# A change to a kernel

A Trainium2 kernel in raw Bass. Each change is traced through the code before it is run; then its result is given, and at the end why.

## The inputs

The reference program's inputs, by name, type and shape:

~~~text
L0_attn_x: float32 [8, 512, 128]
L0_attn_w_q: float32 [8, 8, 16]
L0_attn_w_k: float32 [8, 8, 16]
L0_attn_w_v: float32 [8, 8, 16]
L0_ffn_gate_w: float32 [128, 32]
L0_ffn_shared_gate_w: float32 [128, 256]
L0_ffn_shared_up_w: float32 [128, 256]
L0_ffn_shared_down_w: float32 [256, 128]
L0_ffn_routed_gate_w: float32 [32, 128, 256]
L0_ffn_routed_up_w: float32 [32, 128, 256]
L0_ffn_routed_down_w: float32 [32, 256, 128]
L0_c: float32 [8, 128]
L0_wmod: float32 [128, 768]
~~~

## The kernel

This version passes the check below. Parts that the changes do not touch are left out, as marked.

~~~python
from contextlib import ExitStack
import concourse.bass as bass
from concourse import mybir
F32 = mybir.dt.float32
BF16 = mybir.dt.bfloat16
I32 = mybir.dt.int32
ALU = mybir.AluOpType
ACT = mybir.ActivationFunctionType
AX = mybir.AxisListType
P = 128
D = 128
NB = 8
T = 512
TILES = T // P
HEADS = 16
HEAD_D = D // HEADS
E = 32
F = 256
FC = F // P
TOKENS = NB * T
BLOCKS = (TOKENS - E) // P + E
BLOCKS_PER_LOAD = 8
CAP = TOKENS + P
ROW = D + 1
GAMMA = float(D) ** -0.5
EPS = 1e-5
FLOOR = 0.25
C_ID, C_UP, C_MASK, C_HEAD = 0, P, 2 * P, 3 * P
C_COS = 4 * P
C_SIN = C_COS + TILES * D
C_REV = C_SIN + TILES * D // 2
C_ROW = C_REV + E
C_ALL = C_ROW + 1
class At:
    def __init__(self, k, i=None, period=4):
        self.k, self.i, self.period = k, i, period
    def __add__(self, n):
        return At(self.k + n, self.i, self.period)
    def count(self, per, extra):
        c = per * self.k + extra
        return c if self.i is None else self.i * (per * self.period) + c
    @property
    def number(self):
        return self.count(1, 0)
    def turn(self, ring, per=1, extra=0):
        c = per * (self.k // ring) + extra
        return c if self.i is None else self.i * (per * self.period // ring) + c
def uses_in_order():
    turned, products = [("n1", 0)], [(f"p{j}", 0) for j in range(TILES)]
    for b in range(NB + 2):
# ... lines 51 to 59 left out
        products += [("p3", b + 1)] * nxt
    return {use: n for n, use in enumerate(turned)}, {use: n for n, use in enumerate(products)}
T_USES, Q_USES = uses_in_order()
SORT_STEPS = 3 + (E.bit_length() - 1) + 6
def uses_of_bank(uses, bank):
    return len(range(bank, len(uses), 2))
def use_of(kind, b, uses=T_USES):
    n = uses[kind, b.k]
    return n % 2, n // 2
def product_of(kind, b):
    return use_of(kind, b, Q_USES)
def block_program(nc, x, w_q, w_k, w_v, gate_w, sg_w, su_w, sd_w, rg_w, ru_w, rd_w, c, wmod, table, sel, out):
    with ExitStack() as ctx:
        def sb(name, shape, dt=F32):
            return ctx.enter_context(nc.sbuf_tensor(name, shape, dt))
        def sem(name):
            return ctx.enter_context(nc.semaphore(name))
        bank = [ctx.enter_context(nc.psum_tensor(f"bank{n}", [P, 512], F32)) for n in range(8)]
        sorted_rows = nc.dram_tensor("sorted_rows", (E * CAP + P, ROW), F32).ap()
        routed_rows = nc.dram_tensor("routed_rows", (TOKENS, D), F32).ap()
        w_gu = sb("w_gu", [P, E, 2 * F])
        x_all = sb("x_all", [P, NB, TILES, D])
        xs_all = sb("xs_all", [P, NB, TILES, ROW])
        tab = sb("tab", [P, C_ALL])
# ... lines 84 to 98 left out
        HALF_DOWN = E // 2 * FC * D
# ... lines 100 to 103 left out
        def carver(part):
            at = [0]
            def carve(*shape):
                n = 1
                for size in shape:
                    n *= size
                piece = part[:, at[0]:at[0] + n]
                at[0] += n
                names = "abc"[:len(shape)]
                return piece.rearrange(f"p ({' '.join(names)}) -> p {' '.join(names)}", **dict(zip(names, shape)))
            return carve
# ... lines 115 to 141 left out
        rank_own = sb("rank_own", [P, TILES])
        c_cols = sb("c_cols", [P, NB])
        c_exp = sb("c_exp", [P, NB])
        c_den = sb("c_den", [P, NB])
        c_inv = sb("c_inv", [P, NB])
        c_silu = sb("c_silu", [P, NB])
        g_sign = sb("g_sign", [NB, 2 * D])
        g_abs = sb("g_abs", [NB, 2 * D])
        g_rows = sb("g_rows", [NB, 2 * D])
        n_pad = sb("n_pad", [P, E], I32)
        n_blocks = sb("n_blocks", [P, E], I32)
        PAD = E // 2
        ends = sb("ends", [P, 2, PAD + E])
        before_me = sb("before_me", [P, E])
        blocks_before = sb("blocks_before", [P, E])
        own_before = sb("own_before", [P, 1])
        expert_col = sb("expert_col", [P, 1])
        row_col = sb("row_col", [P, 1])
        expert_row = sb("expert_row", [1, P], I32)
        first_row = sb("first_row", [1, P], I32)
        blank_row = sb("blank_row", [1, E], I32)
        sh_tanh = sb("sh_tanh", [P, 2, T // 2])
        sh_silu = sb("sh_silu", [P, 2, T // 2])
        sh_act_t = sb("sh_act_t", [P, 2, FC, T // 2])
        sh_gated = sb("sh_gated", [P, TILES, D])
        carve = carver(xs_all[:, :, :, :].rearrange("p b j d -> p (b j d)"))
        rows_in = carve(4, ROW)
        rows_t = carve(2, P)
        r_silu = carve(2, F)
        r_act = carve(2, F)
        r_act_t = carve(2, FC, P)
        rows_out = carve(4, D)
        ids_out = sb("ids_out", [P, 4], I32)
        carve = carver(w_gu_flat[:, (E - 8) * 2 * F:])
        sel_all = carve(NB, P)
        sel_sb = sel_all[0:NB]
        wmod_sb = carve(6 * D)
        w_rep = carve(3, D)
        base_tiles = w_gu_flat[:, 0:NB * T].rearrange("p (b n) -> p b n", b=NB)
        ident = tab[:, C_ID:C_ID + P]
        cosines = tab[:, C_COS:C_SIN].rearrange("p (j d) -> p j d", j=TILES)
        sines = tab[:, C_SIN:C_REV].rearrange("p (j d) -> p j d", j=TILES)
        reversed_e = tab[:, C_REV:C_REV + E]
        row_number = tab[:, C_ROW:C_ROW + 1]
        x_tok = x.rearrange("b (j p) d -> p b j d", p=P)
        out_tok = out.rearrange("b (j p) d -> p b j d", p=P)
        routed_tok = routed_rows.rearrange("(b j p) d -> p b j d", p=P, j=TILES)
        s_table = sem("s_table")
        s_cond = sem("s_cond")
        s_weights = sem("s_weights")
        s_x = [sem("s_x_first"), sem("s_x_rest")]
        s_shared_w = sem("s_shared_w")
        s_routed_w = sem("s_routed_w")
        s_down_w = [sem(f"s_down_w{n}") for n in range(E // 8)]
        blank_made = sem("blank_made")
        spare_kept = sem("spare_kept")
        blank_kept = [sem(f"blank_kept{n}") for n in range(4)]
        ids_made = sem("ids_made")
        consts_made = sem("consts_made")
        CONSTS = 6
        pool_consts = sem("pool_consts")
        c_exp_done = sem("c_exp_done")
        c_step = sem("c_step")
        mod_full = sem("mod_full")
        mod_out = sem("mod_out")
        g_step = sem("g_step")
        G_STEPS = 5
        rows_full = sem("rows_full")
        rows_out_done = sem("rows_out_done")
        w_made = sem("w_made")
        wv_ready = sem("wv_ready")
        stat_done = sem("stat_done")
        aggr_done = sem("aggr_done")
        eps_done = sem("eps_done")
        rstd_done = sem("rstd_done")
        norm1_done = sem("norm1_done")
        norm2_done = sem("norm2_done")
        t_full = [sem("t_full0"), sem("t_full1")]
        t_out = [sem("t_out0"), sem("t_out1")]
        q_full = [sem("q_full0"), sem("q_full1")]
        q_out = [sem("q_out0"), sem("q_out1")]
        cos_done = sem("cos_done")
        sin_done = sem("sin_done")
        rot_done = sem("rot_done")
        s_full = sem("s_full")
        max_done = sem("max_done")
        exp_done = sem("exp_done")
        y_full = sem("y_full")
        inv_done = sem("inv_done")
        x2_done = sem("x2_done")
        r_full = sem("r_full")
        r_step = sem("r_step")
        top_done = sem("top_done")
        sig_exp = sem("sig_exp")
        score_done = sem("score_done")
        onehot_done = sem("onehot_done")
        rank_step = sem("rank_step")
        sort_step = sem("sort_step")
        pos_done = sem("pos_done")
        expert_full = sem("expert_full")
        expert_done = sem("expert_done")
        blank_rows_done = sem("blank_rows_done")
        tanh_done = sem("tanh_done")
        silu_done = sem("silu_done")
        gated = sem("gated")
        base_done = sem("base_done")
        scattered = sem("scattered")
        rows_in_s = [sem(f"rows_in_s{n}") for n in range(4)]
        ids_kept = sem("ids_kept")
        c_tfull = sem("c_tfull")
        c_tout = sem("c_tout")
        c_gfull = sem("c_gfull")
        c_silu_done = sem("c_silu_done")
        c_act = sem("c_act")
        c_afull = sem("c_afull")
        c_aout = sem("c_aout")
        c_dfull = sem("c_dfull")
        c_dout = sem("c_dout")
        unsorted = [sem(f"unsorted{n}") for n in range(4)]
        final_in = [sem(f"final_in{n}") for n in range(NB)]
        final_mul = sem("final_mul")
        final_done = sem("final_done")
        stored = sem("stored")
        BT = bank[0:2]
        BQ = bank[2:4]
        BS = bank[4:6]
        BY = bank[6]
        BR = bank[7]
        logits = BR[:, 0:TILES * E].rearrange("p (j e) -> p j e", e=E)
        R0 = 256
        rank_ps = BR[:, R0:R0 + (TILES + 1) * E].rearrange("p (j e) -> p j e", e=E)
        def batches(step):
            for k in range(-1, NB + 2):
                step(At(k))
        def blocks(eng, step):
            for k in range(-1, BLOCKS + 2):
                step(At(k))
        def in_range(b, n):
            return 0 <= b.k < n
        def layer_norm_turn(b, n):
            if n == 0:
                return b.k + 1 + max(0, b.k - 2)
            return min(b.k + 3, NB) + b.k + 1
        block = ctx.enter_context(nc.Block())
        @block.sync
        def _(sp):
            sp.dma_start(tab[:, :], table).then_inc(s_table, 16)
            sp.dma_start(x_all[:, 0], x_tok[:, 0]).then_inc(s_x[0], 16)
            sp.dma_start(sel_sb[:, :, :], sel).then_inc(s_cond, 16)
            sp.dma_start(wmod_sb[:, :], wmod).then_inc(s_cond, 16)
            sp.dma_start(c_cols[:, :], c.rearrange("b d -> d b"), allow_slow_non_contiguous=True).then_inc(s_cond, 16)
            for n, w in enumerate((w_q, w_k, w_v)):
                for q in range(HEAD_D):
                    sp.dma_start(w_rep[q * HEADS:(q + 1) * HEADS, n],
                                 w[q].rearrange("d h -> (d h)").unsqueeze(0).broadcast_to([HEADS, D])
                                 ).then_inc(s_weights, 16)
            sp.dma_start(w_router[:, :], gate_w).then_inc(s_weights, 16)
            for b in range(1, NB):
                sp.dma_start(x_all[:, b], x_tok[:, b]).then_inc(s_x[1], 16)
            sp.dma_start(w_sgu[:, 0], sg_w).then_inc(s_shared_w, 16)
            sp.dma_start(w_sgu[:, 1], su_w).then_inc(s_shared_w, 16)
            sp.dma_start(w_sd[:, :, :], sd_w.rearrange("(c p) n -> p c n", p=P)).then_inc(s_shared_w, 16)
            sp.wait_ge(blank_made, 2)
            sp.dma_start(sorted_rows[E * CAP:E * CAP + P, :], blank[:, :]).then_inc(spare_kept, 16)
            for e in range(0, E, 8):
                if e == E - 8:
                    sp.wait_ge(rows_full, NB // 2)
                    sp.wait_ge(w_made, 3)
                sp.dma_start(w_gu[:, e:e + 8, 0:F], rg_w[e:e + 8].rearrange("e p n -> p e n")).then_inc(s_routed_w, 16)
                sp.dma_start(w_gu[:, e:e + 8, F:2 * F], ru_w[e:e + 8].rearrange("e p n -> p e n")).then_inc(s_routed_w, 16)
            def load_down(e):
                sp.dma_start(w_down[:, e:e + 8], rd_w[e:e + 8].rearrange("e (c p) n -> p e c n", p=P)
                             ).then_inc(s_down_w[e // 8], 16)
            load_down(0)
            load_down(8)
            end = At(NB - 1)
            for half in range(2):
                bk, before = use_of(f"qk{half}", end)
                sp.wait_ge(t_full[bk], before + 1)
            bk, before = product_of("p3", end)
            sp.wait_ge(q_full[bk], before + 1)
            load_down(16)
            load_down(24)
            def row_starts(table, b, n, most):
                _, rows = nc.values_load_multi_w_load_instructions(
                    table[0:1, b:b + n] if b.__class__ is int else table[0:1, bass.ds(b, n)],
                    engines=[mybir.EngineType.SP], min_val=0, max_val=most,
                    skip_runtime_bounds_check_because="DVE makes them from counts of at most TOKENS rows in E experts")
                return rows
            def blanks(g):
                for row in row_starts(blank_row, g.count(4, 0), 4, E * CAP - P):
                    sp.dma_start(sorted_rows[bass.ds(row, P), :], blank[:, :]).then_inc(blank_kept[g.k % 4], 16)
            AHEAD = 2
            sp.wait_ge(blank_rows_done, 1)
            for k in range(AHEAD):
                blanks(At(k))
            sp.wait_ge(spare_kept, 16)
            sp.wait_ge(scattered, 16 * TILES * NB)
            sp.wait_ge(expert_done, 2)
            def load_rows(g):
                for n, row in enumerate(row_starts(first_row, g.count(4, 0), 4, E * CAP)):
                    if g.k >= 1:
                        sp.wait_ge(c_tfull, g.count(4, n - 3))
                        sp.wait_ge(ids_kept, g.count(4, n - 3))
                    if g.i is not None or 4 * g.k + n < BLOCKS:
                        sp.dma_start(rows_in[:, n], sorted_rows[bass.ds(row, P), :]).then_inc(rows_in_s[n], 16)
            def blanks_and_rows(g):
                if g.k + AHEAD < E // 4:
                    blanks(g + AHEAD)
                sp.wait_ge(blank_kept[g.k % 4], g.turn(4, 4 * 16, 4 * 16))
                load_rows(g)
# ... lines 353 to 363 left out
            for b in range(NB):
                sp.wait_ge(final_done, b + 1)
                sp.dma_start(out_tok[:, b], x_all[:, b]).then_inc(stored, 16)
            sp.wait_ge(stored, 16 * NB)
        @block.gpsimd
        def _(pool):
# ... lines 370 to 377 left out
            def rstd_of(b, n):
                pool.wait_ge(aggr_done, layer_norm_turn(b, n))
                nc.gpsimd.tensor_scalar(var_eps[:, n], mean_var[:, n, :, 1], EPS, None, ALU.add).then_inc(eps_done, 1)
                pool.wait_ge(eps_done, layer_norm_turn(b, n))
                nc.gpsimd.tensor_tensor(rstd[:, n], var_eps[:, n], minus_half[:, :], ALU.pow).then_inc(rstd_done, 1)
            def value_weights(b):
                if b.k >= 2:
                    bk, before = product_of("p3", b + -2)
                    pool.wait_ge(q_full[bk], before + 1)
                if b.k == 0:
                    pool.wait_ge(rows_out_done, 4)
                    pool.wait_ge(w_made, 4)
                nc.gpsimd.tensor_tensor(w_qkv[:, b.k % 2, 2 * D:3 * D], w_v_full[:, :],
                                        gate_rows[:, b.k, 0], ALU.mult).then_inc(wv_ready, 1)
            def rope(b, j):
                qk = qkv[:, b.k % 2, j, 0:2 * D].rearrange("p (q i two) -> p q i two", q=2, two=2)
                s = rope_s[:, j % 2].rearrange("p (q i two) -> p q i two", q=2, two=2)
                sine = sines[:, j].unsqueeze(1).broadcast_to([P, 2, D // 2])
                bk, before = product_of(f"p{j}", b)
                pool.wait_ge(q_out[bk], before + 1)
# ... lines 398 to 401 left out
                pool.wait_ge(sin_done, b.count(TILES, j + 1))
                pool.wait_ge(cos_done, b.count(TILES, j + 1))
                if b.k >= 1:
                    bk, before = use_of(f"qk{j // 2}", b + -1)
                    pool.wait_ge(t_full[bk], before + 1)
                r = rot[:, j].rearrange("p (q i two) -> p q i two", q=2, two=2)
                c_ = rope_c[:, j % 2].rearrange("p (q i two) -> p q i two", q=2, two=2)
                nc.gpsimd.tensor_tensor(r[:, :, :, 0], c_[:, :, :, 0], s[:, :, :, 0], ALU.subtract)
                nc.gpsimd.tensor_tensor(r[:, :, :, 1], c_[:, :, :, 1], s[:, :, :, 1], ALU.add).then_inc(rot_done, 1)
            def scatter(b, j):
                if j == 0:
                    bk, before = use_of("h2", b)
                    pool.wait_ge(t_out[bk], before + 1)
                    pool.wait_ge(pos_done, b.k + 1)
                nc.gpsimd.indirect_dma_start(
                    out=sorted_rows, out_offset=bass.IndirectOffsetOnAxis(ap=pos_all[:, b.k, j:j + 1], axis=0),
                    in_=xs_all[:, b.k, j], in_offset=None).then_inc(scattered, 16)
            def step(b):
                if in_range(b + 1, NB):
                    rstd_of(b + 1, 0)
                    value_weights(b + 1)
                if in_range(b + -1, NB):
                    rstd_of(b + -1, 1)
                for j in range(TILES):
                    if in_range(b + 1, NB):
                        rope(b + 1, j)
                    if in_range(b + -2, NB):
                        scatter(b + -2, j)
            pool.wait_ge(ids_made, 1)
            batches(step)
            def block_step(b):
                if in_range(b, BLOCKS):
                    r = b.k % 4
                    if b.k >= 4:
                        pool.wait_ge(unsorted[r], b.turn(4, 16, 0))
                    pool.wait_ge(rows_in_s[r], b.turn(4, 16, 16))
                    nc.gpsimd.tensor_copy(ids_out[:, r:r + 1], rows_in[:, r, D:ROW].bitcast(I32)).then_inc(ids_kept, 1)
                o = b + -2
                if in_range(o, BLOCKS):
                    r = o.k % 4
                    pool.wait_ge(ids_kept, o.count(1, 1))
                    pool.wait_ge(c_dout, o.count(1, 1))
                    nc.gpsimd.indirect_dma_start(
                        out=routed_rows, out_offset=bass.IndirectOffsetOnAxis(ap=ids_out[:, r:r + 1], axis=0),
                        in_=rows_out[:, r], in_offset=None, bounds_check=TOKENS - 1, oob_is_err=False).then_inc(unsorted[r], 16)
            blocks(nc.gpsimd, block_step)
        @block.tensor
        def _(pe):
            pe.wait_ge(s_cond, 48)
            pe.wait_ge(c_step, 3)
            for n, part in enumerate((0, 1, 3, 4)):
                nc.tensor.matmul(BR[:, n * NB:(n + 1) * NB], wmod_sb[:, part * D:(part + 1) * D], c_silu[:, :],
                                 start=True, stop=True)
            for n, part in enumerate((2, 5)):
                last = nc.tensor.matmul(BY[0:NB, n * D:(n + 1) * D], c_silu[:, :], wmod_sb[:, part * D:(part + 1) * D],
                                        start=True, stop=True)
            last.then_inc(mod_full, 1)
            pe.wait_ge(g_step, G_STEPS)
            for b in range(NB):
                last = nc.tensor.matmul(bank[b // 2][:, (b % 2) * 2 * D:(b % 2 + 1) * 2 * D], sel_sb[:, b], g_rows[:, :],
                                        start=True, stop=True)
                if b % 2:
                    last.then_inc(rows_full, 1)
            pe.wait_ge(rows_out_done, 4)
            pe.wait_ge(mod_out, 2)
            pe.wait_ge(consts_made, CONSTS)
            pe.wait_ge(w_made, 4)
            def bank_for(kind, b):
                bk, before = use_of(kind, b)
                if before:
                    pe.wait_ge(t_out[bk], before)
                return BT[bk], t_full[bk]
            def product_bank(kind, b):
                bk, before = product_of(kind, b)
                if before:
                    pe.wait_ge(q_out[bk], before)
                return BQ[bk], q_full[bk]
            def read_out(kind, b):
                bk, before = use_of(kind, b)
                pe.wait_ge(t_out[bk], before + 1)
            def normed_t(b):
                pe.wait_ge(norm1_done, b.count(1, 1))
                to, full = bank_for("n1", b)
                for j in range(TILES):
                    last = nc.tensor.transpose(to[:, j * P:(j + 1) * P], normed[:, b.k % 2, j], ident)
                last.then_inc(full, 1)
            def project(b, j):
                if j == 0:
                    read_out("n1", b)
                    pe.wait_ge(wv_ready, b.count(1, 1))
                to, full = product_bank(f"p{j}", b)
                nc.tensor.matmul(to[:, 0:3 * D], ht[:, b.k % 2, j * P:(j + 1) * P], w_qkv[:, b.k % 2],
                                 start=True, stop=True).then_inc(full, 1)
            def rotated_t(b, half):
                pe.wait_ge(rot_done, b.count(TILES, 2 * half + 2))
                to, full = bank_for(f"qk{half}", b)
                for q in range(2):
                    for j in range(2):
                        last = nc.tensor.transpose(to[:, (2 * q + j) * P:(2 * q + j + 1) * P],
                                                   rot[:, 2 * half + j, q * D:(q + 1) * D], ident)
                last.then_inc(full, 1)
            def scores(b, j):
                if j == 0:
                    read_out("qk0", b)
                    read_out("qk1", b)
                if not (b.k == 0 and j < 2):
                    pe.wait_ge(exp_done, b.count(TILES, j - 1))
                nc.tensor.matmul(BS[j % 2][:, 0:(j + 1) * P], qkt[:, 0, j * P:(j + 1) * P], qkt[:, 1, 0:(j + 1) * P],
                                 start=True, stop=True)
                nc.tensor.matmul(BS[j % 2][:, j * P:(j + 1) * P], ident_b[:, :], mask_b[:, :],
                                 start=False, stop=True, skip_group_check=True).then_inc(s_full, 1)
            def probs_turned(b, j):
                pe.wait_ge(exp_done, b.count(TILES, j + 1))
                to, full = bank_for(f"p{j}", b)
                for k in range(j + 1):
                    last = nc.tensor.transpose(to[:, k * P:(k + 1) * P], probs[:, j % 2, k * P:(k + 1) * P], ident)
                last.then_inc(full, 1)
            def values(b, j):
                read_out(f"p{j}", b)
                if j == 0 and b.k > 0:
                    pe.wait_ge(x2_done, b.count(1, 0))
                for k in range(j + 1):
                    last = nc.tensor.matmul(BY[:, j * D:(j + 1) * D], probs_t[:, j % 2, k],
                                            qkv[:, b.k % 2, k, 2 * D:3 * D], start=(k == 0), stop=(k == j))
                last.then_inc(y_full, 1)
            def second_t(b):
                pe.wait_ge(norm2_done, b.count(1, 1))
                to, full = bank_for("n2", b)
                for j in range(TILES):
                    last = nc.tensor.transpose(to[:, j * P:(j + 1) * P], normed2[:, j], ident)
                last.then_inc(full, 1)
            def route(b):
                read_out("n2", b)
                pe.wait_ge(rank_step, b.count(3, 0) if b.k else 1)
                for j in range(TILES):
                    last = nc.tensor.matmul(logits[:, j], ht2[:, b.k % 2, j * P:(j + 1) * P], w_router[:, :],
                                            start=True, stop=True)
                last.then_inc(r_full, 1)
            def rows_again(b):
                to, full = bank_for("h2", b)
                for j in range(TILES):
                    last = nc.tensor.transpose(to[:, j * P:(j + 1) * P], ht2[:, b.k % 2, j * P:(j + 1) * P], ident)
                last.then_inc(full, 1)
            def rank(b):
                pe.wait_ge(onehot_done, b.count(1, 1))
                nc.tensor.matmul(rank_ps, upper_b[:, :], onehot[:, b.k], start=True, stop=True)
                for j in range(TILES):
                    last = nc.tensor.matmul(rank_ps[:, j + 1:], ones_b[:, :],
                                            onehot[:, b.k, j:j + 1].broadcast_to([P, TILES - j, E]),
                                            start=False, stop=True, skip_group_check=True)
                last.then_inc(r_full, 1)
            def shared_up(b, n):
                half, ch = n // FC, n % FC
                if b.k == 0 and n == 0:
                    pe.wait_ge(s_shared_w, 48)
                to, full = product_bank(f"s{n}", b)
                for gu in range(2):
                    last = nc.tensor.matmul(to[:, gu * T // 2:(gu + 1) * T // 2], w_sgu[:, gu, ch * P:(ch + 1) * P],
                                            ht2[:, b.k % 2, half * T // 2:(half + 1) * T // 2], start=True, stop=True)
                last.then_inc(full, 1)
            def shared_down(b):
                for n in range(2 * FC):
                    bk, before = product_of(f"s{n}", b)
                    pe.wait_ge(q_out[bk], before + 1)
                to, full = product_bank("down", b)
                for j in range(TILES):
                    for ch in range(FC):
                        last = nc.tensor.matmul(to[:, j * D:(j + 1) * D],
                                                sh_act_t[:, j // 2, ch, (j % 2) * P:(j % 2 + 1) * P], w_sd[:, ch],
                                                start=(ch == 0), stop=(ch == FC - 1))
                last.then_inc(full, 1)
            def table_rows():
                pe.wait_ge(sort_step, SORT_STEPS)
                nc.tensor.matmul(BR[0:1, 0:P], expert_col[:, :], ident, start=True, stop=True)
                nc.tensor.matmul(BR[0:1, P:2 * P], row_col[:, :], ident, start=True, stop=True).then_inc(expert_full, 1)
            def step(b):
                now, nxt, prev = in_range(b, NB), in_range(b + 1, NB), in_range(b + -1, NB)
# ... lines 579 to 633 left out
            def rows_turned(b):
                pe.wait_ge(rows_in_s[b.k % 4], b.turn(4, 16, 16))
                if b.k >= 2:
                    pe.wait_ge(c_tout, b.count(1, -1))
                nc.tensor.transpose(bank[b.k % 2][:, 0:P], rows_in[:, b.k % 4, 0:D], ident).then_inc(c_tfull, 1)
            at = {}
            def experts_of(k):
                n = min(BLOCKS_PER_LOAD, BLOCKS - k)
                _, values = nc.values_load_multi_w_load_instructions(
                    expert_row[0:1, k:k + n], engines=[mybir.EngineType.PE], min_val=0, max_val=(E - 1) * FC * D,
                    skip_runtime_bounds_check_because="DVE counts at most E experts and takes the minimum with E - 1")
                for m, value in enumerate(values):
                    at[k + m] = value
            def expert_up(b):
                pe.wait_ge(c_tout, b.count(1, 1))
                if b.k >= 2:
                    pe.wait_ge(c_act, b.count(1, -1))
                nc.tensor.matmul(bank[2 + b.k % 2][:, :], rows_t[:, b.k % 2],
                                 w_gu_flat[:, bass.ds(at[b.k] * (2 * F // (FC * D)), 2 * F)], start=True, stop=True).then_inc(c_gfull, 1)
            def act_turned(b):
                pe.wait_ge(c_act, b.count(1, 1))
                if b.k >= 2:
                    pe.wait_ge(c_aout, b.count(1, -1))
                for ch in range(FC):
                    last = nc.tensor.transpose(bank[4 + b.k % 2][:, ch * P:(ch + 1) * P],
                                               r_act[:, b.k % 2, ch * P:(ch + 1) * P], ident)
                last.then_inc(c_afull, 1)
            def expert_down(b):
                pe.wait_ge(c_aout, b.count(1, 1))
                if b.k >= 2:
                    pe.wait_ge(c_dout, b.count(1, -1))
                for ch in range(FC):
                    last = nc.tensor.matmul(bank[6 + b.k % 2][:, 0:D], r_act_t[:, b.k % 2, ch],
                                            w_down_flat[:, bass.ds(at[b.k] + ch * D, D)],
                                            start=(ch == 0), stop=(ch == FC - 1))
                last.then_inc(c_dfull, 1)
            def block_step(b):
                if in_range(b + 1, BLOCKS):
                    rows_turned(b + 1)
                if in_range(b, BLOCKS):
                    if b.k % BLOCKS_PER_LOAD == 0:
                        experts_of(b.k)
                        if b.k < E:
                            pe.wait_ge(s_down_w[b.k // 8], 16)
                    expert_up(b)
                if in_range(b + -2, BLOCKS):
                    expert_down(b + -2)
                if in_range(b + -1, BLOCKS):
                    act_turned(b + -1)
            blocks(nc.tensor, block_step)
        @block.scalar
        def _(act):
            act.wait_ge(s_cond, 48)
            nc.scalar.activation(c_exp[:, :], c_cols[:, :], ACT.Exp, scale=-1.0).then_inc(c_exp_done, 1)
            for n in range(4):
                act.wait_ge(rows_full, n + 1)
                nc.scalar.copy(gate_rows[:, 2 * n:2 * n + 2].rearrange("p b g d -> p (b g d)"), bank[n][:, :]
                               ).then_inc(rows_out_done, 1)
            def full(kind, b):
                bk, before = use_of(kind, b)
                act.wait_ge(t_full[bk], before + 1)
                return BT[bk], t_out[bk]
            def rotated_out(b, half):
                frm, done = full(f"qk{half}", b)
                nc.scalar.copy(qkt[:, :, half * 2 * P:(half + 1) * 2 * P], frm[:, :].rearrange("p (q t) -> p q t", q=2)
                               ).then_inc(done, 1)
            def modulated_out(b, kind, dest, n):
                frm, done = full(kind, b)
                nc.scalar.activation(dest[:, b.k % 2], frm[:, :], ACT.Identity,
                                     bias=mod_cols[:, n, b.k:b.k + 1],
                                     scale=mod_cols[:, n + 1, b.k:b.k + 1]).then_inc(done, 1)
            def exponentials(b, j):
                act.wait_ge(max_done, b.count(TILES, j + 1))
                kind, of = (f"p{j - 2}", b) if j >= 2 else (f"p{j + 2}", b + -1)
                if of.k >= 0:
                    bk, before = use_of(kind, of)
                    act.wait_ge(t_full[bk], before + 1)
                nc.scalar.activation(probs[:, j % 2, 0:(j + 1) * P], BS[j % 2][:, 0:(j + 1) * P], ACT.Exp,
                                     bias=neg_max[:, j:j + 1], scale=1.0,
                                     accum_out=row_sum[:, b.k % 2, j:j + 1]).then_inc(exp_done, 1)
            def project_out(b, j):
                bk, before = product_of(f"p{j}", b)
                act.wait_ge(q_full[bk], before + 1)
                if j == 0 and b.k >= 2:
                    act.wait_ge(y_full, b.count(TILES, -TILES))
                nc.scalar.copy(qkv[:, b.k % 2, j], BQ[bk][:, 0:3 * D]).then_inc(q_out[bk], 1)
            def probs_out(b, j):
                frm, done = full(f"p{j}", b)
                act.wait_ge(y_full, b.count(TILES, j - 1))
                nc.scalar.copy(probs_t[:, j % 2, 0:j + 1], frm[:, 0:(j + 1) * P].rearrange("p (k t) -> p k t", t=P)
                               ).then_inc(done, 1)
            def second_out(b):
                if b.k >= 2:
                    bk, before = product_of("s3", b + -2)
                    act.wait_ge(q_full[bk], before + 1)
                modulated_out(b, "n2", ht2, 2)
            def sigmoid_exp(b):
                act.wait_ge(top_done, b.count(1, 1))
                nc.scalar.activation(top_exp[:, b.k % 2], top_logit[:, b.k % 2], ACT.Exp, scale=-1.0).then_inc(sig_exp, 1)
            def scaled_out(b):
                frm, done = full("h2", b)
                act.wait_ge(score_done, b.count(1, 1))
                for j in range(TILES):
                    last = nc.scalar.activation(xs_all[:, b.k, j, 0:D], frm[:, j * P:(j + 1) * P], ACT.Copy,
                                                scale=score[:, b.k % 2, j:j + 1])
                last.then_inc(done, 1)
            def shared_tanh(b, n):
                bk, before = product_of(f"s{n}", b)
                act.wait_ge(q_full[bk], before + 1)
                if b.k > 0 or n >= 2:
                    of, out_before = product_of(f"s{(n + 2) % 4}", b if n >= 2 else b + -1)
                    act.wait_ge(q_out[of], out_before + 1)
                nc.scalar.activation(sh_tanh[:, n % 2], BQ[bk][:, 0:T // 2], ACT.Tanh, scale=0.5).then_inc(tanh_done, 1)
            def step(b):
# ... lines 748 to 777 left out
                    project_out(b + 1, 2)
                    project_out(b + 1, 3)
                if now:
                    probs_out(b, 3)
                if prev:
                    sigmoid_exp(b + -1)
                    scaled_out(b + -1)
            act.wait_ge(mod_out, 2)
            batches(step)
            def block_step(b):
                n = b + 1
                if in_range(n, BLOCKS):
                    act.wait_ge(c_tfull, n.count(1, 1))
                    if n.k >= 2:
                        act.wait_ge(c_gfull, n.count(1, -1))
                    nc.scalar.copy(rows_t[:, n.k % 2], bank[n.k % 2][:, 0:P]).then_inc(c_tout, 1)
                if in_range(b, BLOCKS):
                    act.wait_ge(c_gfull, b.count(1, 1))
                    if b.k >= 2:
                        act.wait_ge(c_act, b.count(1, -1))
                    nc.scalar.activation(r_silu[:, b.k % 2], bank[2 + b.k % 2][:, 0:F], ACT.Silu).then_inc(c_silu_done, 1)
                o = b + -2
                if in_range(o, BLOCKS):
                    act.wait_ge(c_dfull, o.count(1, 1))
                    if o.k >= 4:
                        act.wait_ge(unsorted[o.k % 4], o.turn(4, 16, 0))
                    nc.scalar.copy(rows_out[:, o.k % 4], bank[6 + o.k % 2][:, 0:D]).then_inc(c_dout, 1)
            blocks(nc.scalar, block_step)
        @block.vector
        def _(dve):
            V = nc.vector
            dve.wait_ge(s_table, 16)
            V.tensor_copy(ident_b[:, :], ident).then_inc(consts_made, 1)
            V.tensor_copy(upper_b[:, :], tab[:, C_UP:C_UP + P]).then_inc(consts_made, 1)
            V.tensor_copy(mask_b[:, :], tab[:, C_MASK:C_MASK + P]).then_inc(consts_made, 1)
            V.memset(ones_b[:, :], 1.0).then_inc(consts_made, 1)
            V.memset(onehot[:, :, TILES], 0.0).then_inc(consts_made, 1)
            V.memset(ends[:, :, 0:PAD], 0.0).then_inc(consts_made, 1)
            V.memset(ranks[:, 1, TILES], float(E * CAP)).then_inc(rank_step, 1)
            V.memset(own_rank[:, :, :], 0.0).then_inc(rank_step, 1)
            V.memset(sh_gated[:, :, :], 0.0).then_inc(base_done, 1)
            dve.wait_ge(consts_made, CONSTS)
            dve.wait_ge(c_exp_done, 1)
            V.tensor_scalar(c_den[:, :], c_exp[:, :], 1.0, None, ALU.add).then_inc(c_step, 1)
            dve.wait_ge(c_step, 1)
            V.reciprocal(c_inv[:, :], c_den[:, :]).then_inc(c_step, 1)
            dve.wait_ge(c_step, 2)
            V.tensor_tensor(c_silu[:, :], c_cols[:, :], c_inv[:, :], ALU.mult).then_inc(c_step, 1)
            dve.wait_ge(s_weights, 16 * (3 * HEAD_D + 1))
            head = tab[:, C_HEAD:C_HEAD + D]
            V.scalar_tensor_tensor(out=w_qkv[:, 0, 0:D], in0=w_rep[:, 0], scalar=GAMMA, in1=head,
                                   op0=ALU.mult, op1=ALU.mult).then_inc(w_made, 1)
            V.tensor_tensor(w_qkv[:, 0, D:2 * D], w_rep[:, 1], head, ALU.mult).then_inc(w_made, 1)
            V.tensor_tensor(w_v_full[:, :], w_rep[:, 2], head, ALU.mult).then_inc(w_made, 1)
            dve.wait_ge(w_made, 3)
            V.tensor_copy(w_qkv[:, 1, 0:2 * D], w_qkv[:, 0, 0:2 * D]).then_inc(w_made, 1)
            dve.wait_ge(mod_full, 1)
            cols = BR[:, 0:4 * NB].rearrange("p (a two b) -> p a two b", two=2, b=NB)
            kept = mod_cols[:, :, :].rearrange("p (a two) b -> p a two b", two=2)
            V.tensor_copy(kept[:, :, 0], cols[:, :, 0]).then_inc(mod_out, 1)
            V.tensor_scalar(kept[:, :, 1], cols[:, :, 1], 1.0, None, ALU.add).then_inc(mod_out, 1)
            g = BY[0:NB, 0:2 * D]
            V.tensor_scalar(g_sign[:, :], g, 0.0, 2.0, ALU.is_ge, ALU.mult).then_inc(g_step, 1)
            V.tensor_copy(g_abs[:, :], g).then_inc(g_step, 1)
            dve.wait_ge(g_step, 2)
            V.scalar_tensor_tensor(out=g_rows[:, :], in0=g_abs[:, :], scalar=-1.0, in1=g_abs[:, :],
                                   op0=ALU.mult, op1=ALU.max).then_inc(g_step, 1)
            dve.wait_ge(g_step, 3)
            V.tensor_scalar(g_abs[:, :], g_rows[:, :], FLOOR, None, ALU.max).then_inc(g_step, 1)
            dve.wait_ge(g_step, 4)
            V.scalar_tensor_tensor(out=g_rows[:, :], in0=g_sign[:, :], scalar=1.0, in1=g_abs[:, :],
                                   op0=ALU.subtract, op1=ALU.mult).then_inc(g_step, 1)
            def statistics(b, n):
                if n == 0 and b.k == 0:
                    dve.wait_ge(s_x[0], 16)
                if n == 0 and b.k == 1:
                    dve.wait_ge(s_x[1], 16 * (NB - 1))
                if n == 1:
                    dve.wait_ge(x2_done, b.count(1, 1))
                for j in range(TILES):
                    last = V.bn_stats(stats[:, n, j], x_all[:, b.k, j])
                last.then_inc(stat_done, 1)
                dve.wait_ge(stat_done, layer_norm_turn(b, n))
                for j in range(TILES):
                    last = V.bn_aggr(mean_var[:, n, j], stats[:, n, j])
                last.then_inc(aggr_done, 1)
            def normalise(b, n):
                dve.wait_ge(rstd_done, layer_norm_turn(b, n))
                if n == 0 and b.k >= 2:
                    bk, before = use_of("n1", b + -2)
                    dve.wait_ge(t_full[bk], before + 1)
                for j in range(TILES):
                    dest = normed2[:, j] if n else normed[:, b.k % 2, j]
                    last = V.tensor_scalar(dest, x_all[:, b.k, j], mean_var[:, n, j, 0:1], rstd[:, n, j:j + 1],
                                           ALU.subtract, ALU.mult)
                last.then_inc(norm2_done if n else norm1_done, 1)
            def cosine_part(b, j):
                bk, before = product_of(f"p{j}", b)
                dve.wait_ge(q_out[bk], before + 1)
                if not (b.k == 0 and j < 2):
                    dve.wait_ge(rot_done, b.count(TILES, j - 1))
                V.tensor_tensor(rope_c[:, j % 2].rearrange("p (q d) -> p q d", q=2),
                                qkv[:, b.k % 2, j, 0:2 * D].rearrange("p (q d) -> p q d", q=2),
                                cosines[:, j].unsqueeze(1).broadcast_to([P, 2, D]), ALU.mult).then_inc(cos_done, 1)
            def row_max(b, j):
                dve.wait_ge(s_full, b.count(TILES, j + 1))
                if b.k > 0:
                    dve.wait_ge(exp_done, b.count(TILES, j + 1 - TILES))
                V.tensor_reduce(neg_max[:, j:j + 1], BS[j % 2][:, 0:(j + 1) * P], AX.X, ALU.max, negate=True
                                ).then_inc(max_done, 1)
            def probs_out(b, j):
                bk, before = use_of(f"p{j}", b)
                dve.wait_ge(t_full[bk], before + 1)
                if b.k > 0:
                    dve.wait_ge(y_full, b.count(TILES, j + 3 - TILES))
                V.tensor_copy(probs_t[:, j % 2, 0:j + 1], BT[bk][:, 0:(j + 1) * P].rearrange("p (k t) -> p k t", t=P)
                              ).then_inc(t_out[bk], 1)
            def attention_out(b):
                dve.wait_ge(y_full, b.count(TILES, TILES))
                V.reciprocal(row_inv[:, :], row_sum[:, b.k % 2]).then_inc(inv_done, 1)
                dve.wait_ge(inv_done, b.count(1, 1))
                for j in range(TILES):
                    last = V.scalar_tensor_tensor(out=x_all[:, b.k, j], in0=BY[:, j * D:(j + 1) * D],
                                                  scalar=row_inv[:, j:j + 1], in1=x_all[:, b.k, j],
                                                  op0=ALU.mult, op1=ALU.add)
                last.then_inc(x2_done, 1)
            def choose(b):
                dve.wait_ge(r_full, b.count(2, 1))
                V.tensor_reduce(top_logit[:, b.k % 2], logits, AX.X, ALU.max).then_inc(top_done, 1)
                dve.wait_ge(top_done, b.count(1, 1))
                V.tensor_tensor(tied[:, :, :], logits, top_logit[:, b.k % 2].unsqueeze(2).broadcast_to([P, TILES, E]),
                                ALU.is_equal).then_inc(r_step, 1)
                dve.wait_ge(r_step, b.count(3, 1))
                V.tensor_tensor(tied[:, :, :], tied[:, :, :], reversed_e.unsqueeze(1).broadcast_to([P, TILES, E]),
                                ALU.mult).then_inc(r_step, 1)
                dve.wait_ge(r_step, b.count(3, 2))
                V.tensor_reduce(first[:, :], tied[:, :, :], AX.X, ALU.max).then_inc(r_step, 1)
                dve.wait_ge(r_step, b.count(3, 3))
                V.tensor_tensor(onehot[:, b.k, 0:TILES], first[:, :].unsqueeze(2).broadcast_to([P, TILES, E]),
                                reversed_e.unsqueeze(1).broadcast_to([P, TILES, E]), ALU.is_equal
                                ).then_inc(onehot_done, 1)
            def score_of(b):
                dve.wait_ge(sig_exp, b.count(1, 1))
                V.tensor_scalar(top_den[:, :], top_exp[:, b.k % 2], 1.0, None, ALU.add).then_inc(g_step, 1)
                dve.wait_ge(g_step, b.count(1, G_STEPS + 1))
                V.reciprocal(score[:, b.k % 2], top_den[:, :]).then_inc(score_done, 1)
            def ranks_out(b):
                dve.wait_ge(r_full, b.count(2, 2))
                V.tensor_tensor(ranks[:, b.k % 2], rank_ps,
                                ranks[:, (b.k + 1) % 2, TILES:TILES + 1].broadcast_to([P, TILES + 1, E]), ALU.add
                                ).then_inc(rank_step, 1)
                dve.wait_ge(rank_step, b.count(3, 3))
# ... lines 930 to 951 left out
            def shared_out(b):
                bk, before = product_of("down", b)
                dve.wait_ge(q_full[bk], before + 1)
                dve.wait_ge(base_done, b.count(1, 1))
                V.tensor_tensor(sh_gated[:, :, :], BQ[bk][:, :].rearrange("p (j d) -> p j d", j=TILES),
                                gate_rows[:, b.k, 1:2].broadcast_to([P, TILES, D]), ALU.mult).then_inc(q_out[bk], 1)
                dve.wait_ge(q_out[bk], before + 1)
                V.tensor_tensor(x_all[:, b.k], x_all[:, b.k], sh_gated[:, :, :], ALU.add).then_inc(base_done, 1)
            def step(b):
                now, nxt, prev = in_range(b, NB), in_range(b + 1, NB), in_range(b + -1, NB)
# ... lines 962 to 1006 left out
            def chained(ins):
                steps[0] += 1
                ins.then_inc(sort_step, 1)
                dve.wait_ge(sort_step, steps[0])
# ... lines 1011 to 1031 left out
            def tables_out():
                dve.wait_ge(expert_full, 1)
                V.tensor_scalar(expert_row[:, :], BR[0:1, 0:P], float(E - 1), float(FC * D), ALU.min, ALU.mult
                                ).then_inc(expert_done, 1)
                V.tensor_scalar(first_row[:, :], BR[0:1, P:2 * P], float(E * CAP), None, ALU.min
                                ).then_inc(expert_done, 1)
# ... lines 1038 to 1053 left out
            for b in range(NB):
                dve.wait_ge(final_in[b], 16)
                rows = base_tiles[:, b].rearrange("p (j d) -> p j d", j=TILES)
                V.tensor_tensor(rows, rows, gate_rows[:, b, 1:2].broadcast_to([P, TILES, D]), ALU.mult
                                ).then_inc(final_mul, 1)
                dve.wait_ge(final_mul, b + 1)
                V.tensor_tensor(x_all[:, b], x_all[:, b], rows, ALU.add).then_inc(final_done, 1)
_INS = ["L0_attn_x", "L0_attn_w_q", "L0_attn_w_k", "L0_attn_w_v", "L0_ffn_gate_w", "L0_ffn_shared_gate_w",
        "L0_ffn_shared_up_w", "L0_ffn_shared_down_w", "L0_ffn_routed_gate_w", "L0_ffn_routed_up_w",
        "L0_ffn_routed_down_w", "L0_c", "L0_wmod"]
def constants():
# ... lines 1065 to 1069 left out
    table[:, C_MASK:C_MASK + P] = np.where(n[None, :] > n[:, None], np.float32(-3e38), np.float32(0))
    table[:, C_HEAD:C_HEAD + D] = n[:, None] % HEADS == n[None, :] % HEADS
    half = D // 2
    inv_freq = (np.float32(1.0) / np.float32(10000.0) ** (np.arange(half, dtype=np.float32) / np.float32(half)))
# ... lines 1074 to 1079 left out
    table[:, C_ROW] = n
    sel = np.zeros((NB, NB, P), np.float32)
    for b in range(NB):
        sel[b, b] = 1.0
    return table, sel
def kernel(**inputs):
    import numpy as _np
# ... lines 1087 to 1089 left out
    nc = _bacc.Bacc("TRN2", target_bir_lowering=False, num_devices=1)
    table, sel = constants()
    arrays, args = {}, []
    for name, a in [(n, _np.ascontiguousarray(inputs[n])) for n in _INS] + [("table", table), ("sel", sel)]:
        arrays[f"in_{name}"] = a
        args.append(nc.dram_tensor(f"in_{name}", a.shape, _mybir.dt.from_np(a.dtype), kind="ExternalInput").ap())
    args.append(nc.dram_tensor("out_0", (NB, T, D), F32, kind="ExternalOutput").ap())
# ... lines 1097 to 1100 left out
~~~

## The check

Each version is built for the chip and then run in the instruction-level simulator with its race detector on. The run must end, and the outputs must be finite and agree with the reference within bounds. A version can fail by a data race, a semaphore race, a deadlock, NaN or inf, wrong values, a read of memory that it has not written, or a refusal by the build. The simulator fills memory that was never written with NaN and refuses most reads of bytes that still belong to an earlier tile. The race detector takes semaphore waits and drains, with what follows from them, as order. Queue order serves between TensorE's matmuls and transposes, except in the row-tile case below; on another engine it does not order a compute instruction's write after an earlier compute instruction's read, whatever the distance. It also counts as data races, when nothing orders them, two engines on one PSUM bank and 32-partition quadrant, reads included; two matmuls from different row tiles of one tiling mode into one bank and quadrant; and two Pool instructions in which different Q7 cores both read or both write the same 16 partitions, the cores being counted from each operand's start partition. A wait on an engine's compute instruction covers its earlier compute instructions. Most reads of SBUF or PSUM bytes last written under another tensor's name are refused, padding included.

## Change 1, to the kernel above

~~~diff
--- before.py
+++ after.py
@@ -188,6 +188,7 @@
         routed_tok = routed_rows.rearrange("(b j p) d -> p b j d", p=P, j=TILES)
         s_table = sem("s_table")
         s_cond = sem("s_cond")
+        s_sel = sem("s_sel")
         s_weights = sem("s_weights")
         s_x = [sem("s_x_first"), sem("s_x_rest")]
         s_shared_w = sem("s_shared_w")
@@ -285,16 +286,15 @@
         block = ctx.enter_context(nc.Block())
         @block.sync
         def _(sp):
+            sp.dma_start(c_cols[:, :], c.rearrange("b d -> d b"), allow_slow_non_contiguous=True).then_inc(s_cond, 16)
+            sp.dma_start(wmod_sb[:, :], wmod).then_inc(s_cond, 16)
+            sp.dma_start(x_all[:, 0], x_tok[:, 0]).then_inc(s_x[0], 16)
+            for n, w in enumerate((w_q, w_k, w_v)):
+                sp.dma_start(w_rep[:, n].rearrange("(q m) n -> q m n", m=HEADS),
+                             w.rearrange("q d h -> q (d h)").unsqueeze(1).broadcast_to([HEAD_D, HEADS, D])
+                             ).then_inc(s_weights, 16)
+            sp.dma_start(sel_sb[:, :, :], sel).then_inc(s_sel, 16)
             sp.dma_start(tab[:, :], table).then_inc(s_table, 16)
-            sp.dma_start(x_all[:, 0], x_tok[:, 0]).then_inc(s_x[0], 16)
-            sp.dma_start(sel_sb[:, :, :], sel).then_inc(s_cond, 16)
-            sp.dma_start(wmod_sb[:, :], wmod).then_inc(s_cond, 16)
-            sp.dma_start(c_cols[:, :], c.rearrange("b d -> d b"), allow_slow_non_contiguous=True).then_inc(s_cond, 16)
-            for n, w in enumerate((w_q, w_k, w_v)):
-                for q in range(HEAD_D):
-                    sp.dma_start(w_rep[q * HEADS:(q + 1) * HEADS, n],
-                                 w[q].rearrange("d h -> (d h)").unsqueeze(0).broadcast_to([HEADS, D])
-                                 ).then_inc(s_weights, 16)
             sp.dma_start(w_router[:, :], gate_w).then_inc(s_weights, 16)
             for b in range(1, NB):
                 sp.dma_start(x_all[:, b], x_tok[:, b]).then_inc(s_x[1], 16)
@@ -447,7 +447,7 @@
             blocks(nc.gpsimd, block_step)
         @block.tensor
         def _(pe):
-            pe.wait_ge(s_cond, 48)
+            pe.wait_ge(s_cond, 32)
             pe.wait_ge(c_step, 3)
             for n, part in enumerate((0, 1, 3, 4)):
                 nc.tensor.matmul(BR[:, n * NB:(n + 1) * NB], wmod_sb[:, part * D:(part + 1) * D], c_silu[:, :],
@@ -457,6 +457,7 @@
                                         start=True, stop=True)
             last.then_inc(mod_full, 1)
             pe.wait_ge(g_step, G_STEPS)
+            pe.wait_ge(s_sel, 16)
             for b in range(NB):
                 last = nc.tensor.matmul(bank[b // 2][:, (b % 2) * 2 * D:(b % 2 + 1) * 2 * D], sel_sb[:, b], g_rows[:, :],
                                         start=True, stop=True)
@@ -683,7 +684,7 @@
             blocks(nc.tensor, block_step)
         @block.scalar
         def _(act):
-            act.wait_ge(s_cond, 48)
+            act.wait_ge(s_cond, 32)
             nc.scalar.activation(c_exp[:, :], c_cols[:, :], ACT.Exp, scale=-1.0).then_inc(c_exp_done, 1)
             for n in range(4):
                 act.wait_ge(rows_full, n + 1)
@@ -823,7 +824,7 @@
             V.reciprocal(c_inv[:, :], c_den[:, :]).then_inc(c_step, 1)
             dve.wait_ge(c_step, 2)
             V.tensor_tensor(c_silu[:, :], c_cols[:, :], c_inv[:, :], ALU.mult).then_inc(c_step, 1)
-            dve.wait_ge(s_weights, 16 * (3 * HEAD_D + 1))
+            dve.wait_ge(s_weights, 16 * 4)
             head = tab[:, C_HEAD:C_HEAD + D]
             V.scalar_tensor_tensor(out=w_qkv[:, 0, 0:D], in0=w_rep[:, 0], scalar=GAMMA, in1=head,
                                    op0=ALU.mult, op1=ALU.mult).then_inc(w_made, 1)
~~~

### Trace

1. The diff, in order.
 - New semaphore `s_sel`.
 - SP queue head: `c_cols`, `wmod_sb`, `x_all[:, 0]`, three loads of `w_rep[:, n]` in place of 24, then `sel_sb` on `s_sel`, then `tab`.
 - PE: `s_cond` 48 becomes 32, and a wait on `s_sel` 16 is added before the `sel_sb` matmuls.
 - ACT: `s_cond` 48 becomes 32.
 - DVE: `s_weights` 16 * (3 * 8 + 1) = 400 becomes 16 * 4 = 64.

2. `s_sel`. It has one incrementer, the `sel_sb` load (+16), and one printed waiter, PE at 16. The full 16 means all data has landed, by the Trainium skill's DMA page. No clear is printed. The counter is sound.

3. `s_cond`. Two DMAs now increment it, `c_cols` and `wmod_sb`, 32 in all. With two in flight on one semaphore, only the total proves both landed. ACT waits 32 and reads `c_cols`. PE waits 32 and reads `wmod_sb`. The waits equal the total, so no partial mix can satisfy them. DVE reads `c_cols` for `c_silu` after `c_exp_done`, which follows ACT's wait.

4. Does any PE instruction read `sel_sb` before its data? The first matmuls read `wmod_sb` and `c_silu`. The loop `for b in range(NB)` reads `sel_sb[:, b]`, and `pe.wait_ge(s_sel, 16)` stands just above it. That closes it.

5. Does the later overwrite of the carved area still wait long enough? `sel_sb`, `wmod_sb` and `w_rep` lie in `w_gu_flat` from expert 24 on. The load for `e == 24` waits `rows_full` at 4, reached after all eight `sel_sb` matmuls, and these follow the `wmod_sb` matmuls on the same queue. It also waits `w_made` 3, after the three `w_rep` readers. The area stays safe, provided the new loads write only where `w_rep` is.

6. `tab` moves later on SP. DVE opens with `dve.wait_ge(s_table, 16)`, before `ident_b`. DVE's `head` read comes after it. PE's uses of `ident` follow `consts_made` 6. Pool's `sines` use follows `q_out`, which depends on PE having passed `consts_made`. No SP wait stands between these DMAs, so the later position cannot deadlock.

7. `s_weights`. The three loads and `w_router` give 4 * 16 = 64, and the DVE wait is 64. In the old code 24 + 1 loads gave 400. The count agrees. PE reads `w_router` in `route`, after `w_made` 4, which follows that wait.

8. The source of the new load. `w.rearrange("q d h -> q (d h)")` is [8, 128], since the old loop took `w[q]` flattened and broadcast to [16, 128] for q in 0..7. `unsqueeze(1)` and the broadcast give [8, 16, 128] with step 0 in the middle. Repeating a source is allowed. For n = 0, q = 3, the intended rows are partitions 48..63, as before.

9. The destination of the new load. `w_rep = carve(3, D)` is a view of `w_gu_flat`, and `w_rep[:, n]` is [128, 128] with partition in dim 0. `.rearrange("(q m) n -> q m n", m=HEADS)` splits that partition dim: dim 0 has 8 entries that step 16 partitions, dim 1 has 16 entries that step one partition, and dim 2 is 128 contiguous elements. The non-leading dim 1 therefore steps whole partitions of an SBUF tensor. Is that reached by the machine as partitions 16q + m?

10. The Trainium skill's DMA page answers this in its rules for kernel authors. An SBUF-side pattern whose non-leading dim steps whole partitions, such as `(k p) f -> p k f`, builds and runs but mis-addresses. The partition is taken from dim 0 only, and later steps are applied inside that partition's row. The exemption is a destination walked through a shape register; here the pattern is static. The old loop used `w_rep[q * HEADS:(q + 1) * HEADS, n]`, with partition purely in dim 0, so it never met this rule.

11. By hand under that rule.
 - The row of `w_gu` is E * 2F = 32 * 512 = 16384 fp32, 65536 bytes.
 - For q = 0, m = 0 the write lands at partition 0, the intended bytes.
 - For q = 0, m = 1 it lands at partition 0, 65536 bytes further on, past the end of `w_gu`'s row, instead of at partition 1.
 - At m = 3 the step is 196608 bytes, and `w_rep` itself starts past 24 * 512 * 4 = 49152 bytes within `w_gu`. The sum is above 240 KiB, past the 224 KiB of a partition.
 - At m = 15 it is 983040 bytes, far outside.
 - The middle q = 4 does the same from partition 64, and the last, q = 7, from partition 112.
 So only partitions 0, 16, ..., 112 receive `w_rep` data, and the others in 0..127 are never written.

12. What reads it? After `s_weights` 64, `V.scalar_tensor_tensor(... in0=w_rep[:, 0] ...)` reads all 128 partitions. 120 of them hold no write under the per-row reading, since the routed weights for experts 24..31 come only after `w_made` 3. That is a read of never-written memory; the writes from m = 3 are out of bounds before it. `head` contains zeros but multiplying NaN by zero does not clear it.

13. Does the page establish the simulator's behaviour? It states the chip's. If the simulator instead resolves the pattern by flat partition numbering, the 8 * 16 rows are exactly 0..127, all bytes match the old loop, and no other hunk fails. A builder refusal of the out-of-row pattern is also conceivable, though the page says such a pattern builds. Steps of m = 1 and 2 into neighbouring tensors could race with other accesses, but the out-of-range writes belong to the same DMA and are met on every schedule.

14. Weighing. Semaphore counts, the split of `sel`, the reordering and the overwrite guards all close. The riskiest new access is the three-dim SBUF destination of `w_rep[:, n]`, and no line closes it. The forecast is an access out of bounds, or a read of unwritten `w_rep` partitions at the first DVE weight instruction. Flat addressing, which would let it pass, is the main alternative.

Verdict before the run: it reads memory that it has not written, or goes out of bounds (chance of passing: 42 in 100).

### Result

The version was refused by the build.

~~~text
AssertionError: Cannot rearrange SBTensorHandle or PSumTensorHandle across different partitions
  line 1098, in kernel: block_program(nc, *args)
  line 287, in block_program: @block.sync
  line 293, in _: sp.dma_start(w_rep[:, n].rearrange("(q m) n -> q m n", m=HEADS),
~~~

## Trying a fix

Step 9 found it: at line 293 `w_rep[:, n].rearrange("(q m) n -> q m n", m=HEADS)` splits the partition dimension, which the AssertionError refuses. Eight destinations of 16 partitions each per weight keep partitions in dim 0; `s_weights` must then count 24 + 1 loads, 400.

~~~diff
--- before.py
+++ after.py
@@ -291,7 +291,8 @@
             sp.dma_start(x_all[:, 0], x_tok[:, 0]).then_inc(s_x[0], 16)
             for n, w in enumerate((w_q, w_k, w_v)):
-                sp.dma_start(w_rep[:, n].rearrange("(q m) n -> q m n", m=HEADS),
-                             w.rearrange("q d h -> q (d h)").unsqueeze(1).broadcast_to([HEAD_D, HEADS, D])
-                             ).then_inc(s_weights, 16)
+                for q in range(HEAD_D):
+                    sp.dma_start(w_rep[q * HEADS:(q + 1) * HEADS, n],
+                                 w[q].rearrange("d h -> (d h)").unsqueeze(0).broadcast_to([HEADS, D])
+                                 ).then_inc(s_weights, 16)
             sp.dma_start(sel_sb[:, :, :], sel).then_inc(s_sel, 16)
             sp.dma_start(tab[:, :], table).then_inc(s_table, 16)
@@ -825,5 +826,5 @@
             dve.wait_ge(c_step, 2)
             V.tensor_tensor(c_silu[:, :], c_cols[:, :], c_inv[:, :], ALU.mult).then_inc(c_step, 1)
-            dve.wait_ge(s_weights, 16 * 4)
+            dve.wait_ge(s_weights, 16 * (3 * HEAD_D + 1))
             head = tab[:, C_HEAD:C_HEAD + D]
             V.scalar_tensor_tensor(out=w_qkv[:, 0, 0:D], in0=w_rep[:, 0], scalar=GAMMA, in1=head,
~~~

The 24 loads fill partitions 0 to 127 of each `w_rep[:, n]` with no partition split, and with `w_router` they bring `s_weights` to 400, the restored wait. The reordered queue, `s_sel` and the total of 32 on `s_cond` stay. The refusal may have hidden a fault in these, such as a left-out reader of `tab` without its own wait, but the printed readers are ordered, so a pass is likely. Chance of passing: 92 in 100.

The patched version passed the check.

The run confirms that the refusal lay in the destination view and that no second fault shows in the check, though the patched version was not run on a chip. The patch cures the fault and adds no order. It gives up the fold of 24 loads into three, and keeps the new queue order and `s_sel`. The unguarded left-out reader of `tab` that the forecast feared was a guess; the check found none. No other printed line splits an SBUF partition dim.

## Why change 1 failed

The rule that decides the case is the builder's, and it comes from its message: a `rearrange` of an `SBTensorHandle` or `PSumTensorHandle`, as the message puts it, may not go across partitions, and splitting the partition dim does so. The Trainium skill's DMA page warns of the same kind of pattern on the chip. Before the change, `w_rep[q * HEADS:(q + 1) * HEADS, n]` protected these lines, since it takes a range of dim 0 and does not split it.

On a chip. The build refuses this version, so no program exists and nothing reaches a chip.

The trace in hindsight. Step 9 reached the right expression and described it rightly: dim 0 split so that "dim 1 has 16 entries that step one partition". Step 10 then took "builds and runs" as settling the build, and steps 11 and 12 followed a run that never began. Step 13 did name a builder refusal but set it aside with "though the page says such a pattern builds", and the message shows that `rearrange` on an SBUF handle refuses the split. The printed code gave a hint: its rearranges of SBUF tensors keep `p` alone and whole in first place, as in `carver`, while `(j p)` and `(c p)` splits stand only on DRAM tensors such as `x` and `sd_w`.

Step 14's forecast, an access out of bounds or a read of unwritten memory, and its alternative, that flat addressing would let it pass, both fail, since the build refuses the view. The counts in steps 2, 3 and 7 hold for the version they trace. The patched version keeps those of `s_sel` and `s_cond`; its `s_weights` total is 400 again, because it issues 24 loads and not three.

To carry over. When a change folds several DMAs into one by a `rearrange` on the SBUF side, check first whether the pattern splits or merges the partition dim, since the builder refuses a rearrange across partitions. Ask this before tracing what such a pattern would address.
